# A change to a kernel

A Trainium2 kernel in raw Bass. Each change is traced through the code before it is run; then its result is given, and at the end why.

## The inputs

The reference program's inputs, by name, type and shape:

~~~text
x: float32 [16, 64, 128]
ctx_1024: float32 [16, 64, 128]
L0_xattn_igate_w: float32 [4, 384]
L0_xattn_igate_b: float32 [4]
L0_xattn_fgate_w: float32 [4, 384]
L0_xattn_fgate_b: float32 [4]
L0_xattn_out_w: float32 [128]
L0_ffn_input_ids: int32 [2, 64]
L0_ffn_gate_w: float32 [16, 128]
L0_ffn_gate_b: float32 [16]
L0_ffn_w13: float32 [16, 128, 128]
L0_ffn_w2: float32 [16, 128, 64]
L0_ffn_w13_s: float32 [128, 128]
L0_ffn_w2_s: float32 [128, 64]
L1_xattn_W_q: float32 [128, 128]
L1_xattn_b_q: float32 [128]
L1_xattn_W_k: float32 [128, 128]
L1_xattn_b_k: float32 [128]
L1_xattn_W_v: float32 [128, 128]
L1_xattn_b_v: float32 [128]
L1_xattn_W_o: float32 [128, 128]
L1_xattn_b_o: float32 [128]
L1_ffn_router_w: float32 [8, 128]
L1_ffn_w1: float32 [8, 512, 128]
L1_ffn_w2: float32 [8, 128, 512]
~~~

## The kernel

This version passes the check below. Parts that the changes do not touch are left out, as marked.

~~~python
import math
from contextlib import ExitStack
import concourse.bass as bass
from concourse import mybir
ALU = mybir.AluOpType
ACT = mybir.ActivationFunctionType
F32 = mybir.dt.float32
F16 = mybir.dt.float16
BF16 = mybir.dt.bfloat16
I32 = mybir.dt.int32
AX_X = mybir.AxisListType.X
P = 128
E = 128
S = 64
NB = 16
NT = NB * S // P
G = 2
TG = NT // G
N = TG * P
NQ = N // 2
NBG = NB // G
H0, D0 = 4, 32
H1, D1 = 16, 8
X0, TOP0 = 16, 4
PAIRS = X0 // 2 + 1
X1 = 8
FC = 4
XS = 256.0
HS = 16.0
AS = 64.0
VS = 64.0
PS = 1024.0
Q4 = NB * S // 4
LN_EPS = 1e-5
NORM_EPS = 1e-8
ROUTE_SCALE = 2.5
LOWEST = -1e30
SLOTS = 15
ROW = 264
AFTER = FC
DENSE = X1 * FC - AFTER
STEPS = DENSE + SLOTS + AFTER
FETCH = {DENSE - 4: 0, DENSE - 1: 1, DENSE + 3: 2, DENSE + 7: 3}
PACK = {}
_at = 0
for _name, _w in (("ident", 128), ("wg", 3 * 2 * 32), ("gb", 2), ("headmask", 4), ("bq", 4), ("bk", 1),
                  ("out_w", 128), ("bv", 128), ("bo", 128), ("gate_b", 16), ("gate_w", 16), ("router_w", 8)):
    PACK[_name] = (_at, _at + _w)
    _at += _w
PACK_W = _at
def build_program(nc, x, ctx_t, ctx_v, pack, rows, w_first, w_second, qkvo, causal, ident_h, ident_b, sel_first, sel_second, out):
    with ExitStack() as stack:
        def sb(name, shape, dt=F32):
            return stack.enter_context(nc.sbuf_tensor(name, shape, dt))
        def sem(name):
            return stack.enter_context(nc.semaphore(name))
        slots_x = nc.dram_tensor("slots_x", (SLOTS * P, ROW), F16, kind="Internal").ap()
        slots_y = nc.dram_tensor("slots_y", (2 * N + SLOTS * P, E), F32, kind="Internal").ap()
        ps = stack.enter_context(nc.psum_tensor("ps", [P, 8, 512], F32))
        def bank(n):
            return ps[:, n, :]
        qf = sb("qf", [P, 4, N // 2])
        xr = sb("xr", [P, NT, E])
        ctxT = sb("ctxT", [P, NB * S])
        pk = sb("pk", [P, PACK_W])
        rw = sb("rw", [P, 2 * NQ + H0 * P])
        wq = sb("wq", [P, 4, E])
        cz = sb("cz", [P, S], BF16)
        idh = sb("idh", [P, P], F16)
        idb = sb("idb", [P, P], BF16)
        sel0 = sb("sel0", [P, PAIRS, P], F16)
        def pc(name, rows_=P):
            a, b = PACK[name]
            return pk[0:rows_, a:b]
        ident = pc("ident")
        reset_mul, reset_add = rw[:, 0:NQ], rw[:, NQ:2 * NQ]
        head_sel = rw[:, 2 * NQ:].rearrange("a (h s) -> a h s", h=H0)
        wgv = pc("wg").rearrange("p (c m) -> p c m", c=3)
        def shared(name, width):
            arena = sb(name, [P, width])
            at = [0, 0, 0, 0]
            def take(life, shape, dt=F32):
                cols = 1
                for n in shape[1:]:
                    cols *= n
                cols = cols * (2 if dt == F16 else 4) // 4
                a = arena[0:shape[0], at[life]:at[life] + cols]
                at[life] += cols
                assert at[life] <= width, (name, at)
                if dt == F16:
                    a = a.bitcast(F16)
                if len(shape) > 2:
                    dims = " ".join(f"d{i}" for i in range(len(shape) - 1))
                    a = a.rearrange(f"p ({dims}) -> p {dims}", **{f"d{i}": n for i, n in enumerate(shape[1:])})
                return a
            return take
        kept = shared("keys_or_scores", 10 * NB * S)
        work = shared("attention_or_experts", 8192)
        stats = sb("stats", [P, NT, 6])
        mv = sb("mv", [P, NT, 2])
        ve = sb("ve", [P, NT])
        rstd = sb("rstd", [P, NT])
        minus_half = sb("minus_half", [P, 16])
# ... lines 104 to 141 left out
        bqs = sb("bqs", [P, 4])
        we = kept(1, [P, X1, 2 * FC, 2, P], F16)
        qS = kept(1, [P, 4, NB * S], F16)
        rmax = sb("rmax", [P, 2, H1])
# ... lines 146 to 183 left out
        kept_m = kM[:].rearrange("p h c -> p (h c)")
        _a, _b, _c = TG * 2 * ROW, SLOTS * 2 * P, SLOTS * 2 * E
        xrow = kept_m[:, 0:_a].rearrange("p (t k c) -> p t k c", t=TG, k=2)
        xsT = kept_m[:, _a:_a + _b].rearrange("p (n k c) -> p n k c", n=SLOTS, k=2)
        yrow = kept_m[:, _a + _b:_a + _b + _c].bitcast(F32).rearrange("p (n c) -> p n c", n=SLOTS)
        yback = kept_m[:, _a + _b + _c:_a + _b + _c + 16 * E].bitcast(F32).rearrange("p (k t c) -> p k t c", k=2, t=TG)
        xslot = kS[:].rearrange("p j c -> p (j c)")[:, 0:SLOTS * ROW].rearrange("p (n c) -> p n c", n=SLOTS)
        sorted_ = combt[:].rearrange("p g t c -> p (g t c)").bitcast(F32)[:, 0:256]
        names = """in_pack in_ctx in_rows in_v in_cz in_qkvo in_idh in_sel out_done
# ... lines 193 to 205 left out
        def reached(count):
            return max(count, 0) if type(count) is int else count
        def chain(eng, own):
            count = [0]
            def link(ins):
                count[0] += 1
                ins.then_inc(own, 1)
                eng.wait_ge(own, count[0])
            return link
# ... lines 215 to 224 left out
        def qbank(c, jj):
            return (6, 7, 4, 5, 6, 7, 7, 7)[2 * c + jj]
        def prob_of(t):
            return prob_third[:] if t % 3 == 2 else prob[:, t % 3, :]
        def head_outputs(g):
            return ps[:, 4 * g:4 * g + 2, 0:2 * 132].rearrange("p b (th c) -> p b th c", c=33)
        def logit_bank(k, g):
            return 7 if k and g else 4 * g + 1
        def gate_bank(k, g):
            return 4 * g + 2 if (k, g) == (1, 0) else 6 + g
        def up_bank(n):
            return bank((3, 2, 0, 1)[n % 4])
        def staged_half(h):
            return raw[:, h % 2, 3 * P:3 * P + N]
        def sum_bank(q):
            return bank(4 + 2 * (q % 2))
        def expert_bank(e):
            return sum_bank(e + e // (X1 - 1))
        def values_bank(t):
            return bank(0 if t == 5 else 6)
        def turned(t):
            b, c = (5, 0) if t == 7 else (7, P if t == 6 else 0)
            return bank(b)[:, c:c + P]
        def projected(t):
            b, c = (5, P) if t == 7 else (7, 3 * P if t == 6 else 2 * P if t == 5 else P)
            return bank(b)[:, c:c + P]
        def batch(b):
            return range(max(4 * b - 1, 0), 4 * b + 3)
        def rank_at():
            return bank(7)[:, 256:256 + (TG + 1) * X1]
        def tok(g):
            return slice(g * N, (g + 1) * N)
        def gt(g):
            return slice(g * TG, (g + 1) * TG)
        @block.sync
        def _(sp):
# ... lines 261 to 268 left out
            def load_half(h):
                sp.wait_ge(s["wsp1_ready"], reached(h - 1))
                sp.dma_start(staged_half(h), w_second[h // 2, :, (h % 2) * N:(h % 2 + 1) * N]).then_inc(raw_half[h % 2], 16)
# ... lines 272 to 296 left out
            for b in range(4):
# ... lines 298 to 300 left out
                if b == 0:
                    sp.wait_ge(in_slots[0], 16)
            sp.wait_ge(s["y_sent"], 16 * (SLOTS - 1))
            sp.dma_start(yback[:, 1, :, :], back_v[:, 1, :, :]).then_inc(s["in_first"], 16)
            sp.wait_ge(s["y_last"], 16)
# ... lines 306 to 314 left out
        def _(pool):
            fill = chain(pool, s["fill_chain"])
            def rsqrt(l, g):
                pool.wait_ge(s["var_ready"], l * G + g + 1)
                pool.tensor_tensor(rstd[:, gt(g)], ve[:, gt(g)], minus_half[:, 0:TG], ALU.pow).then_inc(s["rstd_ready"], 1)
            def key_mask(h):
                pool.tensor_scalar(kM[:, h, :], kS[:, h // 4, :], pc("headmask")[:, h % 4:h % 4 + 1], 1.0, ALU.mult, ALU.mult)\
                    .then_inc(s["kM_ready"], 1)
# ... lines 323 to 346 left out
            def split_pair(j, p, arrivals, parts=(0, 1)):
                for q in parts:
                    c = slice(0, 2 * P) if q == 0 else slice(2 * P, 3 * P)
                    n = 2 * j + q
                    pool.wait_ge(raw_ready[p], arrivals)
                    pool.wait_ge(s["wsp_ready"], n)
                    pool.tensor_scalar(raws[:, c], raw[:, p, c], XS, 1.0, ALU.mult, ALU.mult).then_inc(s["raws_ready"], 1)
                    pool.wait_ge((s["mm1"], s["mm2"])[q], reached(2 * j - 2))
                    pool.tensor_scalar(wsp[:, p, 0, c], raw[:, p, c], XS, 1.0, ALU.mult, ALU.mult).then_inc(s["wsp_hi"], 1)
                    pool.wait_ge(s["raws_ready"], n + 1)
                    pool.wait_ge(s["wsp_hi"], n + 1)
                    pool.tensor_tensor(wsp[:, p, 1, c], raws[:, c], wsp[:, p, 0, c], ALU.subtract).then_inc(s["wsp_ready"], 1)
            def split_expert(e, parts=(0, 1)):
                p = 1 - e % 2
                for q in parts:
                    c = slice(q * N, (q + 1) * N)
                    n = 2 * e + q
                    if e < 3:
                        pool.wait_ge(raw_half[n % 2], 16 * (n // 2 + 1))
                        given = staged_half(n)
                    else:
                        pool.wait_ge(raw1_ready[p], 16 * ((e - 3) // 2 + 1))
                        given = raw[:, p, c]
                    pool.wait_ge(s["wsp1_ready"], n)
                    pool.tensor_scalar(raws[:, c], given, XS, 1.0, ALU.mult, ALU.mult).then_inc(s["raws1_ready"], 1)
                    high, low = (we[:, e, q * FC:(q + 1) * FC, k, :] for k in range(2))
                    pool.tensor_scalar(high, given.rearrange("p (c m) -> p c m", m=P), XS, 1.0, ALU.mult, ALU.mult)\
                        .then_inc(s["wsp1_hi"], 1)
# ... lines 375 to 399 left out
            for j in range(2, PAIRS):
                split_pair(j, j % 2, 16 * (j // 2 + 1), (1,) if j == 2 else (0, 1))
                if j < 7:
                    key_mask(j - 2)
# ... lines 404 to 409 left out
            pool.wait_ge(s["kM_ready"], 5)
            pool.iota(xslot[:, :, 2 * P:ROW].bitcast(I32), [[P, SLOTS], [0, 4]], base=2 * N, channel_multiplier=1)\
                .then_inc(s["spare_ready"], 1)
            pool.wait_ge(s["wsp_ready"], 2 * PAIRS)
# ... lines 414 to 420 left out
            def add_output_bias(g):
                pool.tensor_tensor(xr[:, gt(g), :], xr[:, gt(g), :], pc("bo").unsqueeze(1).to_broadcast([P, TG, E]), ALU.add)\
                    .then_inc(s["bo_added"], 1)
            def query_parts(c, jj):
                m = 2 * (c - 2) + jj
                js, cs = slice(2 * jj, 2 * jj + 2), slice(c * Q4, (c + 1) * Q4)
                pool.wait_ge(s["q_moved"], 2 * m + 2)
                pool.tensor_scalar(qS[:, js, cs], qf[:, js, :], 1.0, 1.0, ALU.mult, ALU.mult).then_inc(s["q_high"], 1)
                pool.wait_ge(s["q_high"], m + 1)
                pool.tensor_tensor(qS[S:P, js, cs], qf[S:P, js, :], qS[S:P, js, cs], ALU.subtract).then_inc(s["qS_late"], 1)
                pool.wait_ge(s["qS_late"], m + 1)
# ... lines 432 to 461 left out
            for t in range(TG):
                for k in range(2):
                    pool.indirect_dma_start(slots_x, bass.IndirectOffsetOnAxis(place_i[:, t, k:k + 1], 0),
                                            xrow[:, t, k, :], None).then_inc(s["sent"], 16)
            for n in range(SLOTS):
                pool.wait_ge(in_slots[(n + 1) // 4], 16)
                pool.wait_ge(s["y_ready"], n + 1)
                pool.indirect_dma_start(slots_y, bass.IndirectOffsetOnAxis(xslot[:, n, 2 * P:2 * P + 2].bitcast(I32), 0),
                                        yrow[:, n, :], None).then_inc(s["y_sent"] if n < SLOTS - 1 else s["y_last"], 16)
        @block.scalar
        def _(a):
# ... lines 473 to 478 left out
            def copy_xT(l, g, b):
                a.wait_ge(s["xnT_ready"], l * G + g + 1)
                a.activation(xT[:, tok(g)], bank(b), ACT.Copy).then_inc(s["xT_ready"], 1)
# ... lines 482 to 522 left out
            def split_x(l, k, g, b):
                copy_xT(l, g, b)
                a.wait_ge(s["kS_ready"], 16 * 16)
                a.activation(xhi[:, tok(g)], bank(b), ACT.Copy, scale=XS).then_inc(s["xhi_ready"], 1)
            def key_mask(h):
                a.activation(kM[:, h, :], kS[:, h // 4, :], ACT.Copy, scale=pc("headmask")[:, h % 4:h % 4 + 1])\
                    .then_inc(s["kM_late"], 1)
# ... lines 530 to 540 left out
            def copy_gates(k, g):
                a.wait_ge(s["combTp"], k * G + g + 1)
                a.activation(combT[:, g, :], bank(gate_bank(k, g))[:, 0:N // 2].bitcast(F16), ACT.Copy).then_inc(s["combT_ready"], 1)
            a.preload_act_table_set("silu_and_others")
            def silu_step(n, k):
                a.wait_ge(s["mm1"], n + 1)
                a.wait_ge(s["tmul"], reached(n - 1))
                a.activation(act[:, k, :], bank(k), ACT.Silu, scale=1 / (XS * XS)).then_inc(s["silu"], 1)
            def high_step(n, k):
                a.wait_ge(s["hmul"], n + 1)
                a.wait_ge(s["mm2"], reached(n - 1))
                a.activation(hhi[:, k, :], bank(4 + k), ACT.Copy).then_inc(s["hhi_r"], 1)
            def ffn0_step(n, k, last=False):
                if not last:
                    silu_step(n + 1, (k + 1) % 2)
                high_step(n, k)
# ... lines 557 to 571 left out
            def query_high(c, jj):
                a.wait_ge(s["qproj"], 2 * c + jj + 1)
                for j in range(2 * jj, 2 * jj + 2):
                    a.activation(qS[:, j, c * Q4:(c + 1) * Q4], bank(qbank(c, jj))[:, (j % 2) * Q4:(j % 2 + 1) * Q4],
                                 ACT.Identity, bias=bqs[:, j:j + 1]).then_inc(s["qhi_ready"], 1)
            for jj in range(2):
                query_high(0, jj)
            copy_xT(2, 1, 2)
            for jj in range(2):
                query_high(1, jj)
            def copy_oT(t):
                a.wait_ge(s["oTp"], t + 1)
                a.wait_ge(s["oproj"], reached(t))
                a.activation(oT[:, 0, :], turned(t), ACT.Copy).then_inc(s["oT_ready"], 1)
            def exp_scores(t):
                a.wait_ge(s["ssub"], t + 1)
                a.wait_ge(s["pTp"], reached(2 * t - 2))
                a.activation(phi[:, t % 2, :], prob_of(t), ACT.Exp, bias=log_ps[:], scale=D1 ** -0.5 / (AS * AS))\
                    .then_inc(s["phi_ready"], 1)
                a.wait_ge(s["phi_ready"], t + 1)
                a.activation(prob_of(t), prob_of(t), ACT.Exp, bias=log_ps[:], scale=D1 ** -0.5 / (AS * AS))\
                    .then_inc(s["sexp"], 1)
            def gate_tanh(g):
                a.wait_ge(s["rdiff"], g + 1)
                a.activation(rt[:, 1, g, :, 0:X1], rt[:, 0, g, :, 0:X1], ACT.Tanh).then_inc(s["lexp"], 1)
            def copy_pT(t, part):
                a.wait_ge(s["pTp"], 2 * t + part + 1)
                a.wait_ge(s["av"], reached(t - 1))
                a.activation(pT[:, t % 2, part, :].bitcast(F32), bank(4 + part), ACT.Copy).then_inc(s["pT_ready"], 1)
            def copy_two_oT():
                a.wait_ge(s["oTp"], 7)
                a.wait_ge(s["oproj"], 5)
                a.activation(oT[:].rearrange("p i c -> p (i c)"), bank(7)[:, 0:2 * P], ACT.Copy).then_inc(s["oT_ready"], 2)
            def move_queries(c, jj):
                a.wait_ge(s["qproj"], 2 * c + jj + 1)
                if c == 3:
                    a.wait_ge(s["qS_late"], jj + 1)
                for j in range(2 * jj, 2 * jj + 2):
                    a.activation(qf[:, j, :], bank(qbank(c, jj))[:, (j % 2) * Q4:(j % 2 + 1) * Q4], ACT.Identity, bias=bqs[:, j:j + 1])\
                        .then_inc(s["q_moved"], 1)
            for i in range(NT):
                if i >= 4:
                    copy_oT(i - 4)
                if i >= 2:
                    for part in range(2):
                        copy_pT(i - 2, part)
                if i in (2, 3):
                    move_queries(3, i - 2)
                exp_scores(i)
                if i == 0:
                    for jj in range(2):
                        move_queries(2, jj)
            a.preload_act_table_set("gelu_and_others")
            split_x(3, 1, 0, 2)
            copy_oT(4)
            for part in range(2):
                copy_pT(6, part)
            def gelu_step(n):
                a.wait_ge(s["mm1b"], n + 1)
                a.activation(up_bank(n), up_bank(n), ACT.Gelu, scale=1 / (XS * XS)).then_inc(s["gelu"], 1)
            def high1_step(n):
                a.wait_ge(s["gelu"], n + 1)
                a.wait_ge(s["mm2b"], reached(n - 3))
                a.activation(ehi[:, n % 4, :], up_bank(n), ACT.Copy, scale=HS).then_inc(s["hhi1"], 1)
            gelu_step(0)
            for n in range(STEPS):
                if n + 1 < STEPS:
                    gelu_step(n + 1)
                high1_step(n)
                if n < 2:
                    copy_pT(7, n)
                if n == 1:
                    gate_tanh(0)
                if n == 3:
                    copy_two_oT()
                if n == 5:
                    copy_oT(7)
                if n == 11:
                    copy_xT(3, 1, 5)
                if n == 12:
                    a.wait_ge(s["s1"], NT)
                    a.activation(xrow[:, :, :, 0:P], xn[:, gt(1), :].unsqueeze(2).to_broadcast([P, TG, 2, P]), ACT.Copy, scale=XS)\
                        .then_inc(s["rows_hi"], 1)
                if n == 16:
                    gate_tanh(1)
            a.wait_ge(s["y_sent"], 16 * (SLOTS - 1))
            a.wait_ge(s["y_last"], 16)
            for t in (1, 3):
                a.dma_start(yback[:, 0, t, :], back_v[:, 0, t, :]).then_inc(in_back[t], 16)
            for t in (1, 3):
                a.wait_ge(s["summed"], t + 1)
                a.dma_start(out_v[:, TG + t, :], xr[:, TG + t, :]).then_inc(s["out_done"], 16)
        @block.vector
        def _(v):
            stat = chain(v, s["stat_chain"])
            row = chain(v, s["row_chain"])
            head = chain(v, s["head_chain"])
            route = chain(v, s["route_chain"])
            def ln_stats(l, g):
                for t in range(g * TG, (g + 1) * TG):
                    last = v.bn_stats(stats[:, t, :], xr[:, t, :])
                stat(last)
                ln_variance(l, g)
            def ln_variance(l, g):
                for t in range(g * TG, (g + 1) * TG):
                    last = v.bn_aggr(mv[:, t, :], stats[:, t, :])
                stat(last)
                if l:
                    v.wait_ge(s["rstd_ready"], l * G)
                v.tensor_scalar(ve[:, gt(g)], mv[:, gt(g), 1], LN_EPS, None, ALU.add).then_inc(s["var_ready"], 1)
            def ln_apply(l, g):
                v.wait_ge(s["rstd_ready"], l * G + g + 1)
                if l:
                    v.wait_ge(s["xnT_ready"], l * G)
                for t in range(g * TG, (g + 1) * TG):
                    last = v.tensor_scalar(xn[:, t, :], xr[:, t, :], mv[:, t, 0:1], rstd[:, t:t + 1],
                                           ALU.subtract, ALU.mult)
                last.then_inc(s["xn_ready"], 1)
            v.memset(idle[:], 0.0).then_inc(s["idle_set"], 1)
            stat(v.memset(ones_row[:], 0.0))
            v.memset(ones_row[0:1, :], 1.0).then_inc(s["ones_set"], 1)
            stat(v.memset(v1[:], 0.0))
            v.memset(v1[0:S, :, :, 8:9], VS)
            v.memset(v1[S:P, :, :, 17:18], VS).then_inc(s["v1_zero"], 1)
            for g in range(G):
                v.wait_ge(in_x[g], 16)
                ln_stats(0, g)
            v.wait_ge(s["in_pack"], 16)
            v.tensor_tensor(wgc[:], wgv[:, 1, :], wgv[:, 2, :], ALU.add).then_inc(s["wgc_ready"], 1)
# ... lines 701 to 721 left out
            def copy_rows(i):
                v.wait_ge(s["stT"], i + 1)
                for hf in range(2):
                    q = slice(hf * S, (hf + 1) * S)
                    src = bank(4 * i)[q, :].rearrange("p (t g f r) -> p g t f r", g=G, f=2, r=32)[:, :, :, hf, 0:H0]
                    last = v.tensor_copy(sttok[q, i, :, :, :], src) if i == 0 else \
                        v.tensor_scalar(sttok[q, i, :, :, :], src, NORM_EPS, None, ALU.add)
                last.then_inc(s["sttok_ready"], 1)
# ... lines 730 to 767 left out
            def low_x(l, k, g, b):
                v.wait_ge(s["xhi_ready"], k * G + g + 1)
                v.wait_ge(s["kS_ready"], 16 * 16)
                v.scalar_tensor_tensor(xlo[:, tok(g)], bank(b), XS, xhi[:, tok(g)], ALU.mult, ALU.subtract)\
                    .then_inc(s["xlo_ready"], 1)
# ... lines 773 to 800 left out
            def key_mask(h):
                v.wait_ge(s["kS_ready"], 16 * 16)
                v.tensor_scalar(kM[:, h, :], kS[:, h // 4, :], pc("headmask")[:, h % 4:h % 4 + 1], None, ALU.mult)\
                    .then_inc(s["kM_last"], 1)
            def mul_step(n, k):
                v.wait_ge(s["silu"], n + 1)
                v.tensor_tensor(gu[:, k, :], act[:, k, :], bank(2 + k), ALU.mult).then_inc(s["tmul"], 1)
            def gate_step(n, k):
                v.wait_ge(s["cbp"], n + 1)
                v.wait_ge(s["tmul"], n + 1)
                v.scalar_tensor_tensor(bank(4 + k), bank(4 + k), HS / (XS * XS * XS), gu[:, k, :], ALU.mult, ALU.mult)\
                    .then_inc(s["hmul"], 1)
            def low_step(n, k):
                v.wait_ge(s["hhi_r"], n + 1)
                v.wait_ge(s["mm2"], reached(n - 1))
                v.tensor_tensor(hlo[:, k, :], bank(4 + k), hhi[:, k, :], ALU.subtract).then_inc(s["hlo_r"], 1)
            def ffn0_step(n, k, last=False):
                if not last:
                    mul_step(n + 1, (k + 1) % 2)
                low_step(n, k)
                if not last:
                    gate_step(n + 1, (k + 1) % 2)
# ... lines 823 to 834 left out
            def add_y(g):
                v.wait_ge(s["mm2"], reached(2 * PAIRS - 1 + g))
                stat(v.scalar_tensor_tensor(xr[:, gt(g), :], bank(6 + g).rearrange("p (t e) -> p t e", e=E), 1 / (XS * HS),
                                            xr[:, gt(g), :], ALU.mult, ALU.add))
# ... lines 839 to 843 left out
            def scores_of(t):
                return ps[:, 2 * (t % 2):2 * (t % 2) + 2, :].rearrange("p b (h k) -> p (b h) k", k=S)
            def largest(t):
                v.wait_ge(s["s1"], t + 1)
                v.tensor_reduce(rmax[:, t % 2, :], scores_of(t), AX_X, ALU.max).then_inc(s["smax"], 1)
            def subtract_largest(t):
                v.wait_ge(s["smax"], t + 1)
                v.wait_ge(s["plo_ready"], reached(t - 2))
                v.tensor_tensor(prob_of(t).rearrange("p (h k) -> p h k", k=S), scores_of(t),
                                rmax[:, t % 2, :].unsqueeze(2).to_broadcast([P, H1, S]), ALU.subtract).then_inc(s["ssub"], 1)
            def query_low(c, jj):
                v.wait_ge(s["qhi_ready"], 4 * c + 2 * jj + 2)
                for j in range(2 * jj, 2 * jj + 2):
                    q = qS[S:P, j, c * Q4:(c + 1) * Q4]
                    v.scalar_tensor_tensor(q, bank(qbank(c, jj))[S:P, (j % 2) * Q4:(j % 2 + 1) * Q4], bqs[S:P, j:j + 1], q,
                                           ALU.add, ALU.subtract).then_inc(s["qS_ready"], 1)
# ... lines 860 to 862 left out
            def values_of(t):
                return values_bank(t)[:, 0:16 * 9].rearrange("p (h e) -> p h e", e=9)
            def sums_of_weights(t):
                v.wait_ge(s["av"], t + 1)
                v.tensor_scalar(rs1[:].unsqueeze(2), values_of(t)[:, :, 8:9], 0.5 * PS * VS, None, ALU.max).then_inc(s["den1"], 1)
            def invert_sums(t):
                v.wait_ge(s["den1"], t + 1)
                v.reciprocal(rs1b[:], rs1[:]).then_inc(s["rec1"], 1)
            def quotients(t, sign):
                v.wait_ge(s["rec1"], t + 1)
                if sign == 0:
                    v.wait_ge(s["oTp"], reached(t - 1))
                last = v.scalar_tensor_tensor(o1c[:, t % 2, sign, :].rearrange("p (h e) -> p h e", e=D1), values_of(t)[:, :, 0:8], 0.0,
                                              rs1b[:].unsqueeze(2).to_broadcast([P, H1, D1]), (ALU.max, ALU.min)[sign], ALU.mult)
                if sign == 1:
                    last.then_inc(s["o1_ready"], 1)
            def add_attention(t):
                v.wait_ge(s["oproj"], t + 1)
                v.wait_ge(s["bo_added"], t // TG + 1)
                v.tensor_tensor(xr[:, t, :], xr[:, t, :], projected(t), ALU.add).then_inc(s["x_att"], 1)
            def route1_first(g):
                v.wait_ge(s["logits"], G + g + 1)
                v.wait_ge(s["combTp"], G)
                r = rt[:, :, g, :, 0:X1]
                lv = bank(logit_bank(1, g))[:, 0:TG * X0].rearrange("p (t x) -> p t x", x=X0)[:, :, 0:X1]
                route(v.tensor_copy(r[:, 2], lv))
                for t in range(TG):
                    last = v.max(top[:, g, t, :], r[:, 2, t, :])
                route(last)
                route(v.tensor_tensor(rsum[:, g, :].unsqueeze(2), top[:, g, :, 0:1], top[:, g, :, 1:2], ALU.add))
                v.scalar_tensor_tensor(r[:, 0], rsum[:, g, :].unsqueeze(2).to_broadcast([P, TG, X1]), -0.5, r[:, 2],
                                       ALU.mult, ALU.add).then_inc(s["rdiff"], 1)
            def route1_second(g):
                r = rt[:, :, g, :, 0:X1]
                route(v.memset(top[:, g, :, 2:], 3 * LOWEST))
                for t in range(TG):
                    last = v.match_replace(r[:, 3, t, :], top[:, g, t, :], r[:, 2, t, :], LOWEST)
                route(last)
                route(v.tensor_scalar(r[:, 4], r[:, 3], LOWEST / 2, 0.5 / (XS * HS), ALU.is_lt, ALU.mult))
                v.wait_ge(s["lexp"], G + g + 1)
                v.scalar_tensor_tensor(gate1[:], r[:, 1], 1.0, r[:, 4], ALU.add, ALU.mult).then_inc(s["gate1_ready"], 1)
            def x_stats(t):
                v.wait_ge(s["x_att"], t + 1)
                v.bn_stats(stats[:, t, :], xr[:, t, :]).then_inc(s["bn3"], 1)
            def add_two():
                v.wait_ge(s["oproj"], 7)
                v.tensor_tensor(xr[:, 5:7, :], xr[:, 5:7, :], bank(7)[:, 2 * P:4 * P].rearrange("p (t e) -> p t e", e=E), ALU.add)\
                    .then_inc(s["x_att"], 2)
            def choose():
                r = rt[:, :, 1, :, 0:X1]
                route(v.memset(top[:, 1, :, 2:], 3 * LOWEST))
                for t in range(TG):
                    last = v.match_replace(r[:, 3, t, :], top[:, 1, t, :], r[:, 2, t, :], LOWEST)
                route(last)
                v.wait_ge(s["consts_ready"], 1)
                v.tensor_scalar(mask[:, 0:TG * X1].rearrange("p (t x) -> p t x", x=X1), r[:, 3], LOWEST / 2, None, ALU.is_lt)\
                    .then_inc(s["mask_ready"], 1)
# ... lines 920 to 944 left out
            def place_gates():
                r = rt[:, :, 1, :, 0:X1]
                route(v.tensor_scalar(r[:, 4], r[:, 3], LOWEST / 2, 0.5 / (XS * HS), ALU.is_lt, ALU.mult))
                v.wait_ge(s["lexp"], 2 * G)
                route(v.scalar_tensor_tensor(r[:, 1], r[:, 1], 1.0, r[:, 4], ALU.add, ALU.mult))
                route(v.tensor_tensor(r[:, 0], mine, top[:, 1, :, 0:1].to_broadcast([P, TG, X1]), ALU.is_equal))
                route(v.tensor_tensor(r[:, 0], r[:, 0], r[:, 1], ALU.mult))
                route(v.tensor_reduce(gate2[:, 0, :], r[:, 0], AX_X, ALU.add))
                route(v.tensor_reduce(gate2[:, 1, :], r[:, 1], AX_X, ALU.add))
                route(v.tensor_tensor(gate2[:, 1, :], gate2[:, 1, :], gate2[:, 0, :], ALU.subtract))
# ... lines 955 to 989 left out
            def low1_step(n):
                v.wait_ge(s["hhi1"], n + 1)
                v.wait_ge(s["mm2b"], reached(n - 3))
                v.scalar_tensor_tensor(elo[:, n % 4, :], up_bank(n), HS, ehi[:, n % 4, :], ALU.mult, ALU.subtract)\
                    .then_inc(s["hlo1"], 1)
            def add_expert(e):
                v.wait_ge(s["mm2b"], FC * e + FC if e < X1 - 1 else STEPS)
                v.wait_ge(s["gate1_ready"], 1)
                v.wait_ge(s["yacc"], e)
                for t in range(TG):
                    last = v.scalar_tensor_tensor(xr[:, t, :], expert_bank(e)[:, t * P:(t + 1) * P], gate1[:, t, e:e + 1], xr[:, t, :],
                                                  ALU.mult, ALU.add)
                last.then_inc(s["yacc"], 1)
            def copy_slots(b):
                n = batch(b)
                v.wait_ge(s["xsTp"], b + 1)
                v.tensor_copy(xsT[:, n.start:n.stop, :, :].rearrange("p n k c -> p (n k c)"), bank(5)[:, 0:len(n) * P].bitcast(F16))\
                    .then_inc(s["xsT_ready"], 1)
            def result_row(i):
                v.wait_ge(s["mm2b"], DENSE + i + 1)
                v.tensor_reduce(yrow[:, i, :], sum_bank(i + 1)[:, 0:2 * P].rearrange("p (k m) -> p m k", k=2), AX_X, ALU.add)\
                    .then_inc(s["y_ready"], 1)
            for n in range(STEPS):
                low1_step(n)
                if n % FC == 0 and 0 < n <= DENSE:
                    add_expert(n // FC - 1)
                if DENSE < n <= DENSE + SLOTS:
                    result_row(n - DENSE - 1)
                if n in (0, 2):
                    t = 6 + n // 2
# ... lines 1020 to 1045 left out
                if n == 22:
                    place_gates()
                if n in FETCH:
                    copy_slots(FETCH[n])
            def add_slots(k, t):
                x_t = xr[:, TG + t, :]
                return v.scalar_tensor_tensor(x_t, yback[:, k, t, :], gate2[:, k, t:t + 1], x_t, ALU.mult, ALU.add)
# ... lines 1053 to 1061 left out
        def _(pe):
            mm = pe.matmul
            def keep_warm(b, count):
                for _ in range(count):
                    mm(bank(b), idle[:, 0:P], idle[:], start=True, stop=True)
# ... lines 1067 to 1070 left out
            def transpose_norm(l, g, b):
                pe.wait_ge(s["xn_ready"], l * G + g + 1)
                for t in range(TG):
                    last = pe.transpose(bank(b)[:, t * P:(t + 1) * P], xn[:, g * TG + t, :], ident)
                last.then_inc(s["xnT_ready"], 1)
# ... lines 1076 to 1099 left out
            def transpose_rows(i):
                pe.wait_ge((s["cmax_ready"], s["en_ready"])[i], 1)
                pe.wait_ge(s["xT_ready"], i + 1)
                for t in range(TG):
                    if i == 0:
                        for hf in range(2):
                            last = mm(bank(0)[hf * S:(hf + 1) * S, t * P:(t + 1) * P], cmax[:, t * S:(t + 1) * S], ident,
                                      start=True, stop=True)
                    else:
                        last = pe.transpose(bank(4)[:, t * P:(t + 1) * P], enrow[:, t * P:(t + 1) * P], ident)
                last.then_inc(s["stT"], 1)
# ... lines 1111 to 1149 left out
            def v_products(c):
                for b in range(4 * c, 4 * c + 4):
                    o = bank((2, 3, 6, 7)[c])[:, (b % 4) * E:(b % 4 + 1) * E]
                    whole = [(slice(0, P), slice(b * S, (b + 2) * S))]
                    for q, c_ in whole if b < NB - 1 else [(slice(0, S), slice(b * S, (b + 1) * S)), (slice(S, P), slice(0, S))]:
                        mm(o[q, :], ones_row[:, q], pc("bv"), start=True, stop=False)
                        last = mm(o[q, :], ctxT[:, c_], wq[:, 2, :], start=False, stop=True)
                last.then_inc(s["vproj"], 1)
# ... lines 1158 to 1162 left out
            def router(l, k, g, width, name):
                pe.wait_ge(s["xT_ready"], l * G + g + 1)
                for t in range(TG):
                    c = g * N + t * P
                    last = mm(bank(logit_bank(k, g))[:, t * X0:t * X0 + width], xT[:, c:c + P], pc(name), start=True, stop=True)
                last.then_inc(s["logits"], 1)
            def transpose_gates(k, g):
                pe.wait_ge(s["comb_ready"], k * G + g + 1)
                for t in range(TG):
                    last = pe.transpose(bank(gate_bank(k, g))[:, t * S:(t + 1) * S].bitcast(F16), combt[:, g, t, :], idh[:])
                last.then_inc(s["combTp"], 1)
# ... lines 1174 to 1178 left out
            def up0(n, j, k, p):
                inner0(n, j, k, p)
            def inner0(n, j, k, p):
                g = k
                pe.wait_ge(s["wsp_ready"], j * 2 + 1)
                pe.wait_ge(s["silu"], reached(n - 1))
                pe.wait_ge(s["tmul"], reached(n - 1))
                for i in range(2):
                    c = slice(i * P, (i + 1) * P)
                    mm(bank(2 * i + k), wsp[:, p, 0, c], xhi[:, tok(g)], start=True, stop=False)
                    mm(bank(2 * i + k), wsp[:, p, 0, c], xlo[:, tok(g)], start=False, stop=False)
                    last = mm(bank(2 * i + k), wsp[:, p, 1, c], xhi[:, tok(g)], start=False, stop=True)
                last.then_inc(s["mm1"], 1)
            def broadcast0(n, j, k):
                pe.wait_ge(s["hlo_r"], reached(n - 1))
                pick = sel0[:, j, :] if type(j) is int else sel0[:, bass.ds(j, 1), :].rearrange("p a m -> p (a m)")
                mm(bank(4 + k), pick, combT[:, k, :], start=True, stop=True).then_inc(s["cbp"], 1)
            def down0(n, j, k, p, first, last):
                c = slice(2 * P, 3 * P)
                pe.wait_ge(s["wsp_ready"], j * 2 + 2)
                pe.wait_ge(s["hlo_r"], n + 1)
                for t in range(TG):
                    ts = slice(t * P, (t + 1) * P)
                    o = bank(6 + k)[:, ts]
                    mm(o, hhi[:, k, ts], wsp[:, p, 0, c], start=(first and t == 0), stop=False, skip_group_check=True)
                    mm(o, hhi[:, k, ts], wsp[:, p, 1, c], start=False, stop=False, skip_group_check=True)
                    done = mm(o, hlo[:, k, ts], wsp[:, p, 0, c], start=False, stop=last, skip_group_check=True)
                done.then_inc(s["mm2"], 1)
# ... lines 1207 to 1218 left out
            def two_pairs(j, first=False):
                for k in range(4):
                    up0(2 * j + (k + 2), j + (k // 2 + 1), k % 2, (k // 2 + 1) % 2)
                    down0(2 * j + k, j + k // 2, k % 2, k // 2, first and k < 2, False)
                    broadcast0(2 * j + (k + 2), j + (k // 2 + 1), k % 2)
            two_pairs(0, first=True)
# ... lines 1225 to 1232 left out
            def query_products(c, jj):
                pe.wait_ge(s["xT_ready"], 2 * G + c // 2 + 1)
                if c == 2:
                    pe.wait_ge(s["qS_ready"], 2 * jj + 2)
                if c == 3:
                    pe.wait_ge(s["q_moved"], 4 + 2 * jj)
                for j in range(2 * jj, 2 * jj + 2):
                    last = mm(bank(qbank(c, jj))[:, (j % 2) * Q4:(j % 2 + 1) * Q4], wqr[:, j, :], xT[:, c * Q4:(c + 1) * Q4],
                              start=True, stop=True)
                last.then_inc(s["qproj"], 1)
# ... lines 1243 to 1249 left out
            def scores1(t):
                if t < 4:
                    pe.wait_ge(s["qS_ready"], 4 * (t // 2 + 1))
                else:
                    pe.wait_ge(s["qS_late"], 2 * (t // 2 - 1))
                if t == 1:
# ... lines 1256 to 1263 left out
            def transpose_weights(t, part):
                pe.wait_ge(s["qS_ready"], 8)
                pe.wait_ge((s["phi_ready"], s["plo_ready"])[part], t + 1)
                pe.wait_ge(s["pT_ready"], reached(2 * t - 1 + part))
                for c in range(8):
                    last = pe.transpose(bank(4 + part)[:, c * S:(c + 1) * S].bitcast(F16),
                                        (phi, plo)[part][:, t % 2, c * P:(c + 1) * P], idh[:])
                last.then_inc(s["pTp"], 1)
            def weighted_values(t):
                pe.wait_ge(s["v1lo_ready"], 1)
                pe.wait_ge(s["pT_ready"], 2 * t + 2)
                if t == 5:
                    pe.wait_ge(s["ssub"], 7)
                elif t > 5:
                    pe.wait_ge(s["o1_ready"], 5 if t == 6 else 7)
                elif t == 0:
                    pe.wait_ge(s["q_moved"], 2)
                else:
                    pe.wait_ge(s["o1_ready"], reached(t))
                for c in range(8):
# ... lines 1284 to 1289 left out
            def transpose_values(t):
                pe.wait_ge(s["o1_ready"], t + 1)
                if t == 7:
                    pe.wait_ge(s["pT_ready"], 2 * NT)
                else:
                    pe.wait_ge(s["x_att"], min(t, 5))
                pe.wait_ge(s["q_moved"], 8)
                mm(turned(t), o1c[:, t % 2, 0, :], ident, start=True, stop=False)
                mm(turned(t), o1c[:, t % 2, 1, :], ident, start=False, stop=True).then_inc(s["oTp"], 1)
            def output_product(t):
                pe.wait_ge(s["oT_ready"], 7 if t == 5 else t + 1)
                mm(projected(t), oT[:, 1 if t == 6 else 0, :], wq[:, 3, :], start=True, stop=True).then_inc(s["oproj"], 1)
            def part(n):
                m = n if n < DENSE else n - SLOTS
                return m // FC, m % FC
            def up1(n):
                pe.wait_ge(s["hlo1"], reached(n - 3))
                e, c = part(n)
                pe.wait_ge(s["wsp1_ready"], 2 * e + 1)
                mm(up_bank(n), we[:, e, c, 0, :], xhi[:, tok(0)], start=True, stop=False)
                mm(up_bank(n), we[:, e, c, 0, :], xlo[:, tok(0)], start=False, stop=False)
                mm(up_bank(n), we[:, e, c, 1, :], xhi[:, tok(0)], start=False, stop=True).then_inc(s["mm1b"], 1)
            def down1_waits(n):
                e, c = part(n)
                pe.wait_ge(s["wsp1_ready"], 2 * e + 2)
                pe.wait_ge(s["hlo1"], n + 1)
                if n == 0:
                    pe.wait_ge(s["pT_ready"], 2 * NT - 1)
                if c == 0:
                    pe.wait_ge(s["yacc"], reached(e - 1))
                if n == DENSE + SLOTS:
                    pe.wait_ge(s["y_ready"], SLOTS - 1)
            def down1(n, t):
                e, c = part(n)
                ts = slice(t * P, (t + 1) * P)
                o = expert_bank(e)[:, ts]
                mm(o, ehi[:, n % 4, ts], we[:, e, FC + c, 0, :], start=(c == 0 and t == 0), stop=False, skip_group_check=True)
                mm(o, ehi[:, n % 4, ts], we[:, e, FC + c, 1, :], start=False, stop=False, skip_group_check=True)
                last = mm(o, elo[:, n % 4, ts], we[:, e, FC + c, 0, :], start=False, stop=(c == FC - 1), skip_group_check=True)
                if t == TG - 1:
                    last.then_inc(s["mm2b"], 1)
            def ranks():
                pe.wait_ge(s["consts_ready"], 1)
                pe.wait_ge(s["mask_ready"], 1)
                o = rank_at()
                mm(o, tri[:, 0, :], mask[:], start=True, stop=False, skip_group_check=True)
                for t in range(1, TG):
                    mm(o[:, t * X1:TG * X1], tri[:, 1, :], mask[:, 0:(TG - t) * X1], start=False, stop=False, skip_group_check=True)
                for t in range(TG):
                    last = mm(o[:, TG * X1:], tri[:, 1, :], mask[:, t * X1:(t + 1) * X1], start=False, stop=(t == TG - 1),
                              skip_group_check=True)
                last.then_inc(s["rank_ready"], 1)
            def owners():
                pe.wait_ge(s["owner_ready"], 1)
                _, found = nc.values_load_multi_w_load_instructions(
                    owner_i[0:1, 0:SLOTS], engines=(mybir.EngineType.PE,), min_val=0, max_val=X1 - 1,
                    skip_runtime_bounds_check_because="VectorE clamps the count of experts that end before a slot to the last expert")
                return found
            def transpose_slots(b):
                pe.wait_ge(in_slots[b], 16)
                pe.wait_ge(s["xsT_ready"], b)
                for i, n in enumerate(batch(b)):
                    for k in range(2):
                        c = (2 * i + k) * S
                        last = pe.transpose(bank(5)[:, c:c + S].bitcast(F16), xslot[:, n, k * P:(k + 1) * P], idh[:])
                last.then_inc(s["xsTp"], 1)
            def of_expert(e, c, k):
                return we[:, bass.ds(e, 1), c, k, :].rearrange("p a m -> p (a m)")
            def slot_up_waits(i):
                n = DENSE + i
                pe.wait_ge(s["xsT_ready"], (i + 1) // 4 + 1)
                if i == 0:
                    pe.wait_ge(s["wsp1_ready"], 2 * X1)
                pe.wait_ge(s["hlo1"], n - 3)
            def slot_up(i, e, c):
                o = up_bank(DENSE + i)[:, c * P:(c + 1) * P]
                high, low = of_expert(e, c, 0), of_expert(e, c, 1)
                mm(o, high, xsT[:, i, 0, :], start=True, stop=False)
                mm(o, high, xsT[:, i, 1, :], start=False, stop=False)
                last = mm(o, low, xsT[:, i, 0, :], start=False, stop=True)
                if c == FC - 1:
                    last.then_inc(s["mm1b"], 1)
            def slot_down_waits(i):
                n = DENSE + i
                pe.wait_ge(s["hlo1"], n + 1)
                pe.wait_ge(s["yacc"], min(X1 - 1, X1 - 2 + i))
                pe.wait_ge(s["y_ready"], reached(i - 1))
            def slot_down(i, e, c):
                n = DENSE + i
                o = sum_bank(i + 1)
                cs = slice(c * P, (c + 1) * P)
                both = we[:, bass.ds(e, 1), FC + c, :, :].rearrange("p a k m -> p (a k m)")
                mm(o[:, 0:2 * P], ehi[:, n % 4, cs], both, start=(c == 0), stop=False, skip_group_check=True)
                last = mm(o[:, 0:P], elo[:, n % 4, cs], of_expert(e, FC + c, 0), start=False, stop=(c == FC - 1),
                          skip_group_check=True)
                if c == FC - 1:
                    last.then_inc(s["mm2b"], 1)
            for i in range(NT):
                scores1(i)
                if i == 1:
                    query_products(1, 1)
                    for jj in range(2):
                        query_products(2, jj)
                if i >= 3:
                    weighted_values(i - 3)
                if i >= 4:
                    transpose_values(i - 4)
                if i >= 2:
                    transpose_weights(i - 2, 0)
                if i in (2, 3):
                    query_products(3, i - 2)
                if i == NT - 1:
                    output_product(3)
                if i >= 2:
                    transpose_weights(i - 2, 1)
                if 4 <= i < NT - 1:
                    output_product(i - 4)
            transpose_weights(6, 0)
            weighted_values(5)
            transpose_weights(6, 1)
            pe.wait_ge(s["ssub"], NT)
            keep_warm(3, 8)
            transpose_norm(3, 0, 2)
            transpose_values(4)
            keep_warm(3, 3)
            router(3, 1, 0, X1, "router_w")
            keep_warm(3, 3)
            pe.wait_ge(s["xlo_ready"], G + 1)
            pe.wait_ge(s["xhi_ready"], G + 1)
            up1(0)
            up1(1)
            pe.wait_ge(s["o1_ready"], 6)
            up1(2)
            output_product(4)
            transpose_weights(7, 0)
            weighted_values(6)
            transpose_weights(7, 1)
            for n in range(STEPS):
                if n == 0:
                    transpose_values(5)
                    pe.wait_ge(s["rdiff"], 1)
                if n == 1:
                    weighted_values(7)
                if n == 2:
                    transpose_values(6)
                if n == 4:
                    output_product(5)
                    output_product(6)
                    transpose_values(7)
                if n == 6:
                    output_product(7)
                if n == 17:
                    owner = owners()
                if n in FETCH:
                    transpose_slots(FETCH[n])
                m = n + 3
                if m < DENSE or DENSE + SLOTS <= m < STEPS:
                    up1(m)
                elif m < DENSE + SLOTS:
                    slot_up_waits(m - DENSE)
                    slot_up(m - DENSE, owner[m - DENSE], 0)
                if n == 10:
                    pe.wait_ge(s["x_att"], NT)
                    transpose_norm(3, 1, 5)
                if n == 12:
                    router(3, 1, 1, X1, "router_w")
                if n == 14:
                    ranks()
                slots_down = DENSE <= n < DENSE + SLOTS
                if slots_down:
                    slot_down_waits(n - DENSE)
                else:
                    down1_waits(n)
                for c in range(FC):
                    if slots_down:
                        slot_down(n - DENSE, owner[n - DENSE], c)
                    else:
                        down1(n, c)
                    if DENSE <= m < DENSE + SLOTS and c + 1 < FC:
                        slot_up(m - DENSE, owner[m - DENSE], c + 1)
def kernel(**inputs):
    import numpy as np
    import ml_dtypes
    import concourse.bacc as bacc
    from concourse.bass_utils import run_bass_kernel_spmd
    f = {k: np.asarray(v) for k, v in inputs.items()}
    f32 = np.float32
    x = f["x"].reshape(NB * S, E)
    ctx = f["ctx_1024"]
    pack = np.zeros((P, PACK_W), f32)
    def put(name, value):
        a, b = PACK[name]
        pack[:value.shape[0], a:b] = value.reshape(value.shape[0], b - a)
    wg = np.zeros((P, 3, 64), f32)
    gb = np.zeros((P, 2), f32)
    for c in range(3):
        wg[:, c, 0:H0] = f["L0_xattn_igate_w"][:, c * E:(c + 1) * E].T
        wg[:, c, 32:32 + H0] = f["L0_xattn_fgate_w"][:, c * E:(c + 1) * E].T
    for q in range(0, P, 32):
        gb[q:q + H0, 0] = f["L0_xattn_igate_b"]
        gb[q:q + H0, 1] = f["L0_xattn_fgate_b"]
    put("ident", np.eye(P, dtype=f32))
    put("wg", wg)
    put("gb", gb)
    put("headmask", (np.arange(P)[:, None] % 32 // D1 == np.arange(4)[None, :]).astype(f32))
    put("bq", np.tile(f["L1_xattn_b_q"].reshape(4, E // 4).T, (4, 1)))
    put("bk", f["L1_xattn_b_k"][:, None])
    put("out_w", np.broadcast_to(f["L0_xattn_out_w"], (P, E)))
    put("bv", np.broadcast_to(f["L1_xattn_b_v"], (P, E)))
    put("bo", np.broadcast_to(f["L1_xattn_b_o"], (P, E)))
    put("gate_b", np.broadcast_to(f["L0_ffn_gate_b"], (P, X0)))
    put("gate_w", f["L0_ffn_gate_w"].T)
    put("router_w", f["L1_ffn_router_w"].T)
    rows = np.zeros((P, 2 * NQ + H0 * P), f32)
    starts = (np.arange(NQ) % S) == 0
    rows[:, 0:NQ] = ~starts
    rows[:, NQ:2 * NQ] = np.where(starts, LOWEST, 0.0)
    for g in range(G):
        for hf in range(2):
            for h in range(H0):
                c = 2 * NQ + h * P + hf * S
                rows[64 * g + 32 * hf + h, c:c + S] = 1.0
    ctx_v = np.zeros((P, NB, 2, 66), f32)
    for hf in range(2):
        for pair in range(2):
            h = 2 * pair + hf
            ctx_v[hf * S:(hf + 1) * S, :, pair, hf * 33:hf * 33 + D0] = ctx[:, :, h * D0:(h + 1) * D0].transpose(1, 0, 2)
            ctx_v[hf * S:(hf + 1) * S, :, pair, hf * 33 + D0] = 1.0
    w_first = np.zeros((PAIRS, P, 3 * P), f32)
    w13, w2 = f["L0_ffn_w13"], f["L0_ffn_w2"]
    half = w13.shape[1] // 2
    experts = [(w13[e], w2[e]) for e in range(X0)] + [(f["L0_ffn_w13_s"], f["L0_ffn_w2_s"])]
    for e, (up, down) in enumerate(experts):
        j, c = e // 2, (e % 2) * half
        w_first[j, :, c:c + half] = up[0:half].T
        w_first[j, :, P + c:P + c + half] = up[half:].T
        w_first[j, c:c + half, 2 * P:] = down.T
    w_second = np.concatenate([f["L1_ffn_w1"].transpose(0, 2, 1),
                               f["L1_ffn_w2"].transpose(0, 2, 1).reshape(X1, FC, P, E).transpose(0, 2, 1, 3).reshape(X1, P, FC * E)], axis=2)
    qkvo = np.stack([f["L1_xattn_W_q"].T, f["L1_xattn_W_k"].T, f["L1_xattn_W_v"].T, f["L1_xattn_W_o"].T], axis=1)
    causal = np.where(np.arange(S)[None, :] > (np.arange(P) % S)[:, None], LOWEST, 0.0).astype(ml_dtypes.bfloat16)
# ... lines 1531 to 1545 left out
    args = {k: nc.dram_tensor(k, v.shape, mybir.dt.from_np(v.dtype), kind="ExternalInput").ap() for k, v in arrays.items()}
    out = nc.dram_tensor("out", (NB * S, E), F32, kind="ExternalOutput").ap()
# ... lines 1548 to 1551 left out
~~~

## The check

Each version is built for the chip and then run in the instruction-level simulator with its race detector on. The run must end, and the outputs must be finite and agree with the reference within bounds. A version can fail by a data race, a semaphore race, a deadlock, NaN or inf, wrong values, a read of memory that it has not written, or a refusal by the build. The simulator fills memory that was never written with NaN and refuses most reads of bytes that still belong to an earlier tile.

## Change 1, to the kernel above

~~~diff
--- before.py
+++ after.py
@@ -40,7 +40,7 @@
 AFTER = FC
 DENSE = X1 * FC - AFTER
 STEPS = DENSE + SLOTS + AFTER
-FETCH = {DENSE - 4: 0, DENSE - 1: 1, DENSE + 3: 2, DENSE + 7: 3}
+FETCH = {DENSE - 1: 0, DENSE: 1, DENSE + 3: 2, DENSE + 7: 3}
 PACK = {}
 _at = 0
 for _name, _w in (("ident", 128), ("wg", 3 * 2 * 32), ("gb", 2), ("headmask", 4), ("bq", 4), ("bk", 1),
@@ -635,9 +635,13 @@
                 a.activation(ehi[:, n % 4, :], up_bank(n), ACT.Copy, scale=HS).then_inc(s["hhi1"], 1)
             gelu_step(0)
             for n in range(STEPS):
-                if n + 1 < STEPS:
+                if n == DENSE - 1:
+                    high1_step(n)
                     gelu_step(n + 1)
-                high1_step(n)
+                else:
+                    if n + 1 < STEPS:
+                        gelu_step(n + 1)
+                    high1_step(n)
                 if n < 2:
                     copy_pT(7, n)
                 if n == 1:
@@ -1438,14 +1442,12 @@
                     transpose_values(7)
                 if n == 6:
                     output_product(7)
-                if n == 17:
-                    owner = owners()
-                if n in FETCH:
+                if n >= DENSE and n in FETCH:
                     transpose_slots(FETCH[n])
                 m = n + 3
                 if m < DENSE or DENSE + SLOTS <= m < STEPS:
                     up1(m)
-                elif m < DENSE + SLOTS:
+                elif DENSE + 3 <= m < DENSE + SLOTS:
                     slot_up_waits(m - DENSE)
                     slot_up(m - DENSE, owner[m - DENSE], 0)
                 if n == 10:
@@ -1465,8 +1467,15 @@
                         slot_down(n - DENSE, owner[n - DENSE], c)
                     else:
                         down1(n, c)
-                    if DENSE <= m < DENSE + SLOTS and c + 1 < FC:
+                    if DENSE + 3 <= m < DENSE + SLOTS and c + 1 < FC:
                         slot_up(m - DENSE, owner[m - DENSE], c + 1)
+                if n == DENSE - 1:
+                    owner = owners()
+                    transpose_slots(FETCH[n])
+                    for i in range(3):
+                        slot_up_waits(i)
+                        for c in range(FC):
+                            slot_up(i, owner[i], c)
 def kernel(**inputs):
     import numpy as np
     import ml_dtypes
~~~

### Trace

1. The hunks, in order, with DENSE = 8·4−4 = 28, SLOTS = 15, STEPS = 47.
 - `FETCH`: {24:0, 27:1, 31:2, 35:3} becomes {27:0, 28:1, 31:2, 35:3}. It is read by the PE loop and by the vector loop (`copy_slots`); it touches bank 5, `xsT`, `xsTp`, `xsT_ready`.
 - Scalar loop: at n = 27 `high1_step(27)` precedes `gelu_step(28)`. Touches `up_bank`, `ehi`, `gelu`, `hhi1`.
 - PE loop head: `owners()` leaves n = 17; `transpose_slots` here only for n ≥ 28; in-loop slot ups only for m ≥ 31.
 - PE inner loop: parts c = 1..3 of slot ups only for m ≥ 31.
 - PE tail of n = 27: `owners()`, `transpose_slots(0)`, then the full ups of slots 0, 1, 2. Touches banks 5, 3, 2, 0 and `mm1b`.

2. Are all ups still issued once, and in order? For n ≤ 24, m ≤ 27 gives `up1(m)`. At n = 25, 26, 27, m = 28, 29, 30 match neither branch. The tail issues slots 0, 1, 2 in that order, each incrementing `mm1b` at c = 3, so the values are 29, 30, 31. At n = 28, m = 31 is slot 3. At n = 39, m = 42 is slot 14; at n = 40, m = 43 is `up1(43)`; n = 43 gives up1(46). The `mm1b` value is n+1 for every n, as `gelu_step` expects.

3. Is `owner` bound before use? Its first use is the tail of n = 27, just after the assignment. `slot_down` and the in-loop slot ups begin at n = 28. The wait `pe.wait_ge(s["owner_ready"], 1)` travels with the load. The name is bound in time.

4. PE at n = 25..27 does only downs. `down1_waits(27)` needs `hlo1` ≥ 28, hence `low1_step(27)`, hence `hhi1` ≥ 28, hence `high1_step(27)`. Question: does scalar block on `gelu_step(28)` first? That step waits `mm1b` ≥ 29, given by slot 0's up, which now follows `down1(27)`. In the new scalar order `high1_step(27)` comes first, waiting `gelu` ≥ 28 and `mm2b` ≥ 24. `gelu_step(27)` ran at scalar n = 26 on `mm1b` ≥ 28, from up1(27) issued at PE n = 24. `mm2b` 24 is from down1(23). The reorder closes this cycle.

5. Vector at n = 25, 26: low1 needs `hhi1` 26, 27; scalar reaches these through gelu 26, 27 on `mm1b` ≤ 28. At n = 24 vector runs `add_expert(5)` on `mm2b` ≥ 24, already issued. Nothing there now waits on slot work, since `copy_slots(0)` has moved to 27.

6. PE tail at n = 27: `transpose_slots(0)` waits `in_slots[0]` ≥ 16 and `xsT_ready` ≥ 0. Then `slot_up_waits(0)`: `xsT_ready` ≥ 1, `wsp1_ready` ≥ 16, `hlo1` ≥ 25. Vector at n = 27 runs low1_step(27), skips add_expert (27 % 4 = 3), then `copy_slots(0)` waiting `xsTp` ≥ 1. Low1_step(27) was needed by down1(27) anyway, so vector is at the copy once the transposes land. Slots 1 and 2 need `xsT_ready` (2)//4+1 = 1 and (3)//4+1 = 1. Batch 0 is range(0, 3), covering slots 0 to 2 exactly. `hlo1` thresholds are 26 and 27. No block.

7. PE at n = 28: `transpose_slots(1)` waits `in_slots[1]` and `xsT_ready` ≥ 1 (met). Then `slot_up_waits(3)` needs `xsT_ready` ≥ 4//4+1 = 2 and `hlo1` ≥ 28. The 2 comes from vector n = 28, after low1_step(28) and add_expert(6). Could low1_step(28) depend on something PE issues later? It needs `hhi1` ≥ 29 and `mm2b` ≥ 25. Scalar: gelu_step(28) on `mm1b` 29, then at n = 28 gelu_step(29) on `mm1b` 30, then high1_step(28). Both ups were issued in the tail. `add_expert(6)` needs `mm2b` ≥ 28, from down1(27), and `yacc` ≥ 6. `copy_slots(1)` needs `xsTp` ≥ 2, issued just before PE's wait. The chain completes. PE then takes `slot_down_waits(0)`: `hlo1` ≥ 29, `yacc` ≥ 6, both supplied.

8. Middle and late trips: n = 31 transposes batch 2 (slots 7..10) before slot_up(6), which needs (7)//4+1 = 2; slot 7 at n = 32 needs 3. Vector copies batch 2 at its n = 31 after low1_step(31) and result_row(2). Low1_step(31) needs `hhi1` 32, behind gelu_step(32) on `mm1b` 33, which is slot 4, issued during PE n = 29. result_row(2) needs `mm2b` 31, the down of n = 30. n = 35 is the same with batch 3, range(11, 15). These trips close.

9. PSUM reuse in the tail. n = 28, 29, 30 use banks 3, 2, 0, last held by n = 24, 25, 26. `hlo1` ≥ 25, 26, 27 are the ends of vector reads of those; each low1 waited for the matching `hhi1`, so scalar's reads are over too. Vector and scalar can still be on bank 1 (n = 27), which the tail does not write. The Trainium skill's PSUM page says two engines on one bank and quadrant collide even at different addresses, so bank 5 matters: `transpose_slots(1)` waits for `xsT_ready` ≥ 1, after vector's read of batch 0. Sums live in banks 4 and 6; bank 7 is not touched here.

10. Accumulation groups. All three ups of one 128-column part finish before the next part's `start=True` in the same bank. The next start may clear the written bits, but the earlier part has no more additions. In-loop parts of slot 3 lie in bank 1 while downs go to banks 6 and 4, so starts do not cut each other.

11. Scalar's in-place gelu on bank 3 for n = 28 runs now after high1_step(27), in bank 1. Its data comes through `mm1b` ≥ 29. `ehi[:, 28 % 4]` is written after `mm2b` ≥ 25, which is down1(24)'s end, its former reader. Only PE increments `mm1b` and `mm2b`, in issue order, which the skill's TensorE page gives as completion order for matmuls.

12. Late reads: `owner_i` is read after n = 27 rather than 17. Whether its bytes are rewritten between is not decided by printed code; the place lines are partly left out. The visible `place_gates` at n = 22 writes `rt` and `gate2`, not that name. `xslot` is read later, and its rows are awaited by `in_slots`. `xsT` written later has the same wait and a disjoint slice of `kept_m` from `yrow` and `yback`.

13. Weighing: no printed wait is unmet, counts match, and operands are unchanged in kind. The riskiest new access is the tail's write of banks 3, 2, 0 and its dependence on scalar order; `pe.wait_ge(s["hlo1"], n - 3)` and the `n == DENSE - 1` branch close it. The forecast is a pass, with the unseen storage of `owner_i` as the remaining doubt.

Verdict before the run: it passes the check (chance of passing: 92 in 100).

### Result

The version passed the check. It also gave the right result on a Trainium2 chip.

## Why change 1 passed

A near version deadlocked:

~~~text
DeadlockException: Deadlock detected!
simulate(): machine quiescent with 30 timeline(s) still parked — deadlock:
  core 0 I-1089: parked on SemWait { wait: SyncWait { sync_type: semaphore, id: 211, ant_name: Some("mm1b"), wait_mode: sem_ge_imm, wait_value: Some(29), wait_reg: None }, receive_overhead_ns: 8 }
  core 0 I-139: parked on SemWait { wait: SyncWait { sync_type: semaphore, id: 233, ant_name: Some("y_sent"), wait_mode: sem_ge_imm, wait_value: Some(224), wait_reg: None }, receive_overhead_ns: 0 }
[cut]
~~~

From that version to this one:

~~~diff
--- before.py
+++ after.py
@@ -636,7 +636,11 @@
             gelu_step(0)
             for n in range(STEPS):
-                if n + 1 < STEPS:
+                if n == DENSE - 1:
+                    high1_step(n)
                     gelu_step(n + 1)
-                high1_step(n)
+                else:
+                    if n + 1 < STEPS:
+                        gelu_step(n + 1)
+                    high1_step(n)
                 if n < 2:
                     copy_pT(7, n)
~~~

The place most easily broken is n = 27 (`DENSE - 1`). PE now issues slot 0's up, the source of `mm1b` 29, only after `down1(27)`, whose `pe.wait_ge(s["hlo1"], n + 1)` needs 28. That 28 comes from `low1_step(27)`, which needs `hhi1` 28 from `high1_step(27)`.

In the near version scalar ran `gelu_step(28)` before `high1_step(27)`, so scalar waited for `mm1b` 29, PE for `hlo1` 28 and vector for `hhi1` 28: a cycle. The message shows `mm1b` parked at 29, likely `gelu_step(28)`. The wait for `y_sent` 224 = 16·14 is downstream, since slot results never get sent.

Under `if n == DENSE - 1:` this version calls `high1_step(n)` first. Its needs are already on the way: `gelu` 28 from scalar n = 26, fed by `up1(27)` at PE n = 24, and `mm2b` 24 from `down1(23)`. So `down1(27)` can run, the tail issues slots 0, 1 and 2, and `mm1b` reaches 31.

The rule is from the code: an in-order queue must not wait for a count whose producer waits on that queue's later instruction. In the passing kernel slot 0's up was issued at PE n = 25, before `down1(27)`, so the old order was safe. The chip result is a separate run.

The trace in hindsight. The forecast was right. Step 4 decided it, by following `hlo1`, `hhi1` and `mm1b` around the cycle and finding that the reorder opens it.

Step 9 is false where it says "Vector and scalar can still be on bank 1 (n = 27)". The tail follows `down1_waits(27)`, which waits for `hlo1` ≥ 28; `low1_step(27)` signals that after `hhi1` 28, so both engines are done with bank 1 for n = 27. The tail's own thresholds of 25, 26 and 27 are therefore already met.

Step 12 rested on left-out lines for `owner_i`; the pass answers that doubt in the simulator, and the right result on the chip answers it there for that run.

To carry over. When a producer is moved later on one queue, past a wait, check each consumer queue for an instruction that waits on that producer while standing ahead of the instruction that would satisfy the wait.
